# A change to a kernel

A Trainium2 kernel in Tile. Each change is traced through the code before it is run; then its result is given, and at the end why.

## The inputs

The reference program's inputs, by name, type and shape:

~~~text
x: float32 [8, 2048, 128]
adj: int32 [2048, 2048]
L0_gnn_W: float32 [128, 128]
L0_gnn_a: float32 [256, 1]
L0_gnn_node_weights: float32 [2048]
L0_gnn_node_bias: float32 [2048]
L0_gnn_ln_gamma: float32 [128]
L0_gnn_ln_beta: float32 [128]
L1_gnn_W_q: float32 [128, 128]
L1_gnn_W_k: float32 [128, 128]
L1_gnn_W_v: float32 [128, 128]
L1_gnn_W_o: float32 [128, 128]
L1_gnn_b_o: float32 [128]
L2_gnn_W_self: float32 [128, 128]
L2_gnn_b_self: float32 [128]
L2_gnn_W_neigh: float32 [128, 128]
L2_gnn_b_neigh: float32 [128]
L3_gnn_W: float32 [128, 128]
L3_gnn_a: float32 [256, 1]
~~~

## The kernel

This version passes the check below.

~~~python
import math
from contextlib import ExitStack
import concourse.bass as bass
import concourse.tile as tile
from concourse import mybir
from concourse.masks import make_identity
from concourse._compat import with_exitstack
F32 = mybir.dt.float32
BF16 = mybir.dt.bfloat16
FP8 = mybir.dt.float8e4
I8 = mybir.dt.int8
I32 = mybir.dt.int32
AF = mybir.ActivationFunctionType
ALU = mybir.AluOpType
AX = mybir.AxisListType
P = 128
EPS = 1e-5
ALPHA = 0.2
BIG = float(2.0**127)
HIGHEST = 3.0e38
UP = float(2.0**80)
NH = 4
HD = 32
@with_exitstack
def gnn_kernel(
    ctx: ExitStack,
    tc: tile.TileContext,
    x: bass.AP,
    adj: bass.AP,
    W0: bass.AP,
    a0: bass.AP,
    node_w: bass.AP,
    node_b: bass.AP,
    ln_g: bass.AP,
    ln_b: bass.AP,
    W_q: bass.AP,
    W_k: bass.AP,
    W_v: bass.AP,
    W_o: bass.AP,
    b_o: bass.AP,
    W_self: bass.AP,
    b_self: bass.AP,
    W_neigh: bass.AP,
    b_neigh: bass.AP,
    W3: bass.AP,
    a3: bass.AP,
    out: bass.AP,
):
    nc = tc.nc
    B, N, F = x.shape
    T = N // P
    G = T // 4
    assert F == P and N == 2048
    def pool(name, bufs, **kw):
        return ctx.enter_context(tc.tile_pool(name=name, bufs=bufs, **kw))
    const = pool("const", 1)
    xp = pool("xp", 12)
    kp = pool("kp", 5)
    qp = pool("qp", 2)
    ep = pool("ep", 4)
    tp = pool("tp", 5)
    op = pool("op", 1)
    mp = pool("mp", 4)
    mg = pool("mg", 2)
    mtp = pool("mtp", 3)
    bp = pool("bp", 1)
    h0p = pool("h0p", 1)
    sp2 = pool("sp2", 1)
    hp3 = pool("hp3", 4)
    cp = pool("cp", 6)
    gp = pool("gp", 5)
    abp = pool("abp", 2)
    hpp = pool("hpp", 1)
    sm = pool("sm", 3)
    sl = pool("sl", 8)
    dr = pool("dr", 1, space=bass.MemoryType.DRAM)
    dr2 = pool("dr2", 2, space=bass.MemoryType.DRAM)
    ps4 = pool("ps4", 1, space=bass.MemoryType.PSUM)
    ps1 = pool("ps1", 2, space=bass.MemoryType.PSUM)
    psa = pool("psa", 1, space=bass.MemoryType.PSUM)
    psg = pool("psg", 1, space=bass.MemoryType.PSUM)
    count = [0]
    def new(pool_, tag, s, shape, dt=F32):
        count[0] += 1
        return pool_.tile(list(shape), dt, tag=tag, name=f"{s}_{count[0]}")
    def small(s, shape, dt=F32):
        return new(sl if s.startswith("ln_") else sm, s, s, shape, dt)
    def psum1(s, shape=(P, 4, P), dt=F32):
        return new(ps1, "ps1", s, shape, dt)
    def chunk(s):
        return new(cp, "c", s, (P, 512))
    def flat(t):
        return t.rearrange("p k f -> p (k f)")
    def bc_last(ap, n):
        return ap.unsqueeze(2).to_broadcast([ap.shape[0], ap.shape[1], n])
    def bc_mid(ap, n):
        return ap.unsqueeze(1).to_broadcast([ap.shape[0], n, ap.shape[1]])
    def x_chunk(b, g):
        return x[b, g * 512 : (g + 1) * 512, :].rearrange("(t p) f -> p t f", p=P)
    xs = {}
    def load_x(b):
        ts = []
        for g in range(G):
            t = new(xp, "x", "x", (P, 4, F))
            nc.sync.dma_start(out=t, in_=x_chunk(b, g))
            ts.append(t)
        xs[b].extend(ts)
    ident = const.tile([P, P], F32, name="ident")
    make_identity(nc, ident)
    ident_bf = const.tile([P, P], BF16, name="ident_bf")
    nc.vector.tensor_copy(ident_bf, ident)
    stack = const.tile([P, HD], F32, name="stack")
    nc.vector.tensor_reduce(
        stack, ident.rearrange("p (g d) -> p d g", g=4), AX.X, ALU.add
    )
    neg_half = const.tile([P, T], F32, name="neg_half")
    nc.gpsimd.memset(neg_half, -0.5)
    def load_w(name, ap):
        t = const.tile([P, P], F32, name=name)
        nc.scalar.dma_start(out=t, in_=ap)
        return t
    def load_row(name, ap):
        t = const.tile([P, P], F32, name=name)
        nc.scalar.dma_start(out=t, in_=ap.partition_broadcast(P))
        return t
    w0 = load_w("w0", W0)
    wq = load_w("wq", W_q)
    wk = load_w("wk", W_k)
    wv = load_w("wv", W_v)
    wo = load_w("wo", W_o)
    wself = load_w("wself", W_self)
    wneigh = load_w("wneigh", W_neigh)
    w3 = load_w("w3", W3)
    gam = load_row("gam", ln_g)
    bet = load_row("bet", ln_b)
    bo1 = load_row("bo1", b_o)
    bself = load_row("bself", b_self)
    bneigh = load_row("bneigh", b_neigh)
    nc.vector.tensor_scalar(bo1, bo1, -1.0, None, ALU.add)
    NR = 2 * T + 4
    rows = const.tile([NR, P], F32, name="rows")
    nc.scalar.dma_start(out=rows[0:T], in_=node_w.rearrange("(t p) -> t p", p=P))
    nc.scalar.dma_start(out=rows[T : 2 * T], in_=node_b.rearrange("(t p) -> t p", p=P))
    nc.scalar.dma_start(out=rows[2 * T : 2 * T + 2], in_=a0.rearrange("(c f) o -> c (f o)", c=2))
    nc.scalar.dma_start(out=rows[2 * T + 2 : NR], in_=a3.rearrange("(c f) o -> c (f o)", c=2))
    cols = const.tile([P, NR], F32, name="cols")
    pcol = psum1("pcol", (P, NR))
    nc.tensor.transpose(pcol, rows, ident[:NR, :NR])
    nc.vector.tensor_copy(cols, pcol)
    nw1 = const.tile([P, T], F32, name="nw1")
    nc.vector.tensor_scalar(nw1, cols[:, 0:T], 1.0, None, ALU.add)
    nb = cols[:, T : 2 * T]
    a12_0 = cols[:, 2 * T : 2 * T + 2]
    a12_3 = cols[:, 2 * T + 2 : NR]
    w3T = const.tile([P, P], F32, name="w3T")
    pw3 = psum1("pw3", (P, P))
    nc.tensor.transpose(pw3, w3, ident)
    nc.vector.tensor_copy(w3T, pw3)
    wa3 = const.tile([P, 2], F32, name="wa3")
    pwa = psum1("pwa", (P, 2))
    nc.tensor.matmul(pwa, w3, a12_3, start=True, stop=True)
    nc.vector.tensor_copy(wa3, pwa)
    GROUPS = [(0, 3), (3, 3), (6, 3), (9, 3), (12, 2), (14, 2)]
    pm_all = [dr.tile([P, N], I8, tag=f"pm{it}", name=f"pm_all{it}") for it in range(T)]
    mt_all = [dr.tile([P, T, 512], FP8, tag=f"mt{g}", name=f"mt_all{g}") for g in range(G)]
    mg_all = [
        dr.tile([P, T, n * P], FP8, tag=f"mg{k}", name=f"mg_all{k}")
        for k, (_, n) in enumerate(GROUPS)
    ]
    dv_all = [dr.tile([P, 512], F32, tag=f"dv{g}", name=f"dv_all{g}") for g in range(G)]
    hb_all = [dr.tile([P, 4, P], F32, tag=f"hb{g}", name=f"hb_all{g}") for g in range(G)]
    class Steps(list):
        def add(self, weight, *fns):
            self.append((weight, fns))
        def skewed(self, n, stages, weight):
            for step in range(n + len(stages) - 1):
                fns = [
                    (lambda f=stages[s], i=step - s: f(i))
                    for s in reversed(range(len(stages)))
                    if 0 <= step - s < n
                ]
                self.add(weight * max(len(fns) / len(stages), 0.5), *fns)
        @property
        def weight(self):
            return sum(w for w, _ in self)
    def run(fns):
        for f in fns:
            f()
    def merged(a, b, share=1.0):
        out = Steps()
        wa, wb = a.weight, b.weight
        done = 0.0
        k = 0
        for w, fns in a:
            out.add(w, *fns)
            done += w
            gone = sum(v for v, _ in b[:k])
            while k < len(b) and gone / wb < done / wa / share:
                out.add(*((b[k][0],) + tuple(b[k][1])))
                gone += b[k][0]
                k += 1
        for w, fns in b[k:]:
            out.add(w, *fns)
        return out
    def norm_stages(src, dst, relu=False):
        st = {}
        def stats(g):
            s = small("ln_s", (P, 4, 6))
            mv = small("ln_mv", (P, 4, 2))
            t = src(g)
            for k in range(4):
                nc.vector.bn_stats(s[:, k, :], t[:, k, :])
            for k in range(4):
                nc.vector.bn_aggr(mv[:, k, :], s[:, k, :])
            ve = small("ln_ve", (P, 4))
            nc.vector.tensor_scalar(ve, mv[:, :, 1], EPS, None, ALU.add)
            st[g] = (mv, ve)
        def root(g):
            mv, ve = st[g]
            r = small("ln_r", (P, 4))
            nc.gpsimd.tensor_tensor(r, ve, neg_half[:, 0:4], ALU.pow)
            st[g] = (mv, r)
        def apply(g):
            mv, r = st.pop(g)
            t, d = src(g), dst(g)
            for k in range(4):
                nc.vector.tensor_scalar(
                    d[:, k, :], t[:, k, :], mv[:, k, 0:1], r[:, k : k + 1],
                    ALU.subtract, ALU.mult,
                )
        def shift(g):
            mv, r = st[g]
            m = small("ln_m", (P, 4))
            nc.vector.scalar_tensor_tensor(m, mv[:, :, 0], -1.0, r, ALU.mult, ALU.mult)
            st[g] = (m, r)
        def apply_relu(g):
            m, r = st.pop(g)
            t, d = src(g), dst(g)
            for k in range(4):
                nc.scalar.activation(
                    d[:, k, :], t[:, k, :], AF.Relu, bias=m[:, k : k + 1], scale=r[:, k : k + 1]
                )
        return [stats, root, shift, apply_relu] if relu else [stats, root, apply]
    def turn(src, dst, func=AF.Copy):
        pt = psum1("ptr")
        for k in range(4):
            nc.tensor.transpose(pt[:, k, :], src[:, k, 0:P], ident)
        nc.scalar.activation(dst, flat(pt), func)
    def rows_times(srcT, w, name):
        pt = psum1(name)
        for k in range(4):
            nc.tensor.matmul(pt[:, k, :], srcT[:, k * P : (k + 1) * P], w, start=True, stop=True)
        return pt
    def along_free(col, pt):
        for k in range(col.shape[1]):
            nc.tensor.transpose(pt[:, k, :], col[:, k : k + 1].to_broadcast([P, P]), ident)
    def gat_scores(st, g, hT, a12):
        if g == 0:
            st["s1"] = small("s1", (P, T))
            st["s2"] = small("s2", (P, T))
            st["s2a"] = small("s2a", (P, T))
            st["s2n"] = small("s2n", (P, T))
        c = slice(4 * g, 4 * g + 4)
        pc = psum1("psc", (P, 4, 2))
        for k in range(4):
            nc.tensor.matmul(pc[:, k, :], hT[:, k * P : (k + 1) * P], a12, start=True, stop=True)
        nc.vector.tensor_copy(st["s1"][:, c], pc[:, :, 0])
        nc.vector.tensor_copy(st["s2"][:, c], pc[:, :, 1])
        nc.vector.tensor_scalar(st["s2a"][:, c], st["s2"][:, c], ALPHA, None, ALU.mult)
        nc.vector.tensor_scalar(st["s2n"][:, c], st["s2"][:, c], -1.0 / UP, None, ALU.mult)
    def gat_rows(st, g):
        if g == 0:
            st["s2b"] = new(sp2, "s2b", "s2b", (P, N))
        pt = psum1("ps2b")
        along_free(st["s2n"][:, 4 * g : 4 * g + 4], pt)
        nc.scalar.copy(st["s2b"][:, g * 512 : (g + 1) * 512], flat(pt))
    def gat_maximum(st, it):
        if st.get("mn") is None:
            st["mn"] = small("mn", (P, T))
        pm = new(mg, "pm", "pmg", (P, N), I8)
        nc.sync.dma_start(out=pm, in_=pm_all[it])
        dump = new(op, "dump", "dump", (P, N), BF16)
        nc.vector.tensor_tensor_reduce(
            dump, st["s2b"], pm, UP, HIGHEST, ALU.add, ALU.min, st["mn"][:, it : it + 1]
        )
    def gat_loop(st, finish, maxima):
        steps = Steps()
        gr = {}
        def fetch(k):
            i0, n = GROUPS[k]
            gr[k] = {"mt": [], "e": {}}
        def fetch_mask(k, half):
            i0, n = GROUPS[k]
            t = new(mtp, "mt", "mg", (P, 8, n * P), FP8)
            nc.sync.dma_start(out=t, in_=mg_all[k][:, half * 8 : half * 8 + 8, :])
            gr[k]["mt"].append(t)
        def maximum(k, q):
            i0, n = GROUPS[k]
            if maxima and q < n:
                gat_maximum(st, i0 + q)
        def shifts(k):
            i0, n = GROUPS[k]
            s1 = st["s1"][:, i0 : i0 + n]
            u = small("gu", (P, 3))[:, 0:n]
            nc.vector.tensor_tensor(u, s1, st["mn"][:, i0 : i0 + n], ALU.subtract)
            m = small("gm", (P, 3))[:, 0:n]
            nc.vector.scalar_tensor_tensor(m, u, ALPHA, u, ALU.mult, ALU.max)
            ca = small("ca", (P, 3))[:, 0:n]
            nc.vector.tensor_tensor(ca, s1, m, ALU.subtract)
            cb = small("cb", (P, 3))[:, 0:n]
            nc.vector.scalar_tensor_tensor(cb, s1, ALPHA, m, ALU.mult, ALU.subtract)
            gr[k]["ca"], gr[k]["cb"] = ca, cb
        def spread(k, c):
            n = GROUPS[k][1]
            pt = psum1("pab", (P, n, P))
            along_free(gr[k]["c" + c], pt)
            t = new(abp, c, c, (P, n * P))
            nc.scalar.copy(t, flat(pt))
            gr[k][c] = t
        def ahead(k):
            if k >= len(GROUPS):
                return []
            return [
                [lambda: fetch(k), lambda: maximum(k, 0)],
                [lambda: fetch_mask(k, 0), lambda: maximum(k, 1)],
                [lambda: maximum(k, 2)],
                [lambda: shifts(k)],
                [lambda: spread(k, "a")],
                [lambda: spread(k, "b")],
            ]
        def low(k, jp):
            n = GROUPS[k][1]
            if jp == 2:
                fetch_mask(k, 1)
            e = new(gp, "ge", "ge", (P, 2, n * P))
            gr[k]["e"][jp] = e
            for c in range(2):
                j = 2 * jp + c
                nc.scalar.activation(
                    e[:, c, :], gr[k]["b"], AF.Identity, bias=st["s2a"][:, j : j + 1]
                )
        def high(k, jp):
            e = gr[k]["e"][jp]
            for c in range(2):
                j = 2 * jp + c
                nc.vector.scalar_tensor_tensor(
                    e[:, c, :], gr[k]["a"], st["s2"][:, j : j + 1], e[:, c, :], ALU.add, ALU.max
                )
        def exps(k, jp):
            e = gr[k]["e"][jp]
            nc.scalar.activation(e, e, AF.Exp)
        def masked(k, jp):
            e = gr[k]["e"][jp]
            mt = gr[k]["mt"][jp // 4][:, (2 * jp) % 8 : (2 * jp) % 8 + 2, :]
            nc.vector.scalar_tensor_tensor(e, mt, BIG, e, ALU.mult, ALU.min)
        def product(k, jp):
            n = GROUPS[k][1]
            if jp == 0:
                gr[k]["acc"] = new(psg, "g", "gacc", (P, n, P + 1))
            e = gr[k]["e"].pop(jp)
            for c in range(2):
                j = 2 * jp + c
                for q in range(n):
                    nc.tensor.matmul(
                        gr[k]["acc"][:, q, :],
                        e[:, c, q * P : (q + 1) * P],
                        st["haug"][:, j, :],
                        start=(j == 0 and q == 0),
                        stop=(j == T - 1),
                        skip_group_check=True,
                    )
        def ended(k, jp):
            if jp != T // 2 - 1:
                return
            i0, n = GROUPS[k]
            acc = gr[k]["acc"]
            rec = small("grec", (P, 3))[:, 0:n]
            nc.vector.reciprocal(rec, acc[:, :, P])
            finish(i0, n, acc, rec)
            del gr[k]
        for fns in ahead(0):
            steps.add(2.0, *fns)
        items = []
        for k in range(len(GROUPS)):
            items += [(k, jp) for jp in range(T // 2)] + [None]
        stages = [low, high, exps, masked, product, ended]
        nxt = []
        for step in range(len(items) + len(stages) - 1):
            fns = []
            if step < len(items) and items[step]:
                k, jp = items[step]
                if jp == 0:
                    nxt = ahead(k + 1)
                if 0 < jp <= len(nxt):
                    fns += nxt[jp - 1]
            for s in reversed(range(len(stages))):
                if 0 <= step - s < len(items) and items[step - s]:
                    fns.append(lambda f=stages[s], a=items[step - s]: f(*a))
            steps.add(2.6, *fns)
        return steps
    def layer0_ahead(b):
        st, h, hT, h2T = {}, {}, {}, {}
        def load(g):
            h[g] = new(hp3, "h", "h", (P, 4, P))
            nc.sync.dma_start(out=h[g], in_=x_chunk(b, g))
        def weigh(g):
            for k in range(4):
                t = 4 * g + k
                nc.gpsimd.tensor_scalar(
                    h[g][:, k, :], h[g][:, k, :], nw1[:, t : t + 1], nb[:, t : t + 1],
                    ALU.mult, ALU.add,
                )
        def turned(g):
            hT[g] = chunk("h0T")
            turn(h.pop(g), hT[g])
        def project(g):
            if g == 0:
                st["haug"] = new(h0p, "h0", "haug", (P, T, P + 1))
                nc.gpsimd.memset(st["haug"][:, :, P : P + 1], 1.0)
            pt = rows_times(hT.pop(g), w0, "ph")
            nc.scalar.copy(st["haug"][:, 4 * g : 4 * g + 4, 0:P], pt)
        def hv(g):
            return st["haug"][:, 4 * g : 4 * g + 4, 0:P]
        def scale(g):
            nc.gpsimd.tensor_tensor(hv(g), hv(g), bc_mid(gam, 4), ALU.mult)
        def shift(g):
            nc.gpsimd.tensor_tensor(hv(g), hv(g), bc_mid(bet, 4), ALU.add)
        def turned2(g):
            h2T[g] = chunk("h0nT")
            turn(hv(g), h2T[g])
        steps = Steps()
        steps.skewed(
            G,
            [load]
            + norm_stages(lambda g: h[g], lambda g: h[g], relu=True)
            + [weigh, turned, project]
            + norm_stages(hv, hv)
            + [scale, shift, turned2, lambda g: gat_scores(st, g, h2T.pop(g), a12_0)],
            1.0,
        )
        return st, steps
    def layer0_maxima(st):
        steps = Steps()
        st["mn"] = None
        for g in range(G):
            steps.add(1.0, lambda g=g: gat_rows(st, g))
        for it in range(T):
            steps.add(1.0, lambda it=it: gat_maximum(st, it))
        return steps
    def layer0_loop(b, st):
        xb = xs[b]
        def finish(i0, n, acc, rec):
            hq = new(hpp, "hp", "hp", (P, 3, P))
            ex = new(hpp, "ex", "ex", (P, 3, P))
            for q in range(n):
                nc.vector.scalar_tensor_tensor(
                    hq[:, q, :], acc[:, q, 0:P], rec[:, q : q + 1], st["haug"][:, i0 + q, 0:P],
                    ALU.mult, ALU.add,
                )
            nc.scalar.activation(ex[:, 0:n, :], hq[:, 0:n, :], AF.Exp)
            for q in range(n):
                xg = xb[(i0 + q) // 4][:, (i0 + q) % 4, :]
                nc.vector.scalar_tensor_tensor(xg, ex[:, q, :], 1.0, xg, ALU.min, ALU.add)
                nc.vector.scalar_tensor_tensor(xg, hq[:, q, :], 0.0, xg, ALU.max, ALU.add)
        return gat_loop(st, finish, False)
    attn, ready = {}, {}
    def before_attention(b):
        xb = xs[b]
        h, hT = {}, {}
        qd = [new(dr2, f"qd{g}", "qd", (P, 512)) for g in range(G)]
        kd = [new(dr2, f"kd{g}", "kd", (P, 512)) for g in range(G)]
        vd = [new(dr2, f"vd{g}", "vd", (NH, P, 4, HD)) for g in range(G)]
        attn[b] = (qd, kd, vd)
        ready[b] = 0
        def hdst(g):
            if g not in h:
                h[g] = new(hp3, "h", "h", (P, 4, P))
            return h[g]
        def turned(g):
            hT[g] = chunk("h1T")
            turn(h.pop(g), hT[g], AF.Relu)
            nc.gpsimd.tensor_tensor(xb[g], xb[g], bc_mid(bo1, 4), ALU.add)
        def project(g):
            pq = psum1("pq", (P, 512))
            nc.tensor.matmul(pq, wq, hT[g], start=True, stop=True)
            qs = chunk("qs")
            nc.scalar.activation(qs, pq, AF.Copy, scale=-1.0 / (math.sqrt(HD) * UP))
            nc.sync.dma_start(out=qd[g], in_=qs)
            pk = psum1("pk", (P, 512))
            nc.tensor.matmul(pk, wk, hT[g], start=True, stop=True)
            kc = chunk("kc")
            nc.scalar.copy(kc, pk)
            nc.sync.dma_start(out=kd[g], in_=kc)
        def project_v(g):
            pv = rows_times(hT.pop(g), wv, "pv")
            vc = chunk("vc")
            nc.scalar.copy(
                vc.rearrange("p (h k d) -> p h k d", h=NH, k=4),
                pv.rearrange("p k (h d) -> p h k d", h=NH),
            )
            nc.sync.dma_start(
                out=vd[g].rearrange("h p k d -> p h (k d)"),
                in_=vc.rearrange("p (h c) -> p h c", h=NH),
            )
            ready[b] += 1
        steps = Steps()
        steps.skewed(
            G,
            norm_stages(lambda g: xb[g], hdst) + [turned, project, project_v],
            1.0,
        )
        return steps
    def layer2(b):
        xb = xs[b]
        st, h = {}, {}
        hd = [new(dr2, f"hd{g}", "hd", (P, 512)) for g in range(G)]
        def hdst(g):
            if g not in h:
                h[g] = new(hp3, "h", "h", (P, 4, P))
            return h[g]
        def part0(g):
            if g == 0:
                st["hm"] = new(bp, "big", "hm", (P, T, 3, P), BF16)
            t = chunk("h2T")
            turn(h[g], t, AF.Relu)
            nc.sync.dma_start(out=hd[g], in_=t)
            nc.scalar.activation(st["hm"][:, 4 * g : 4 * g + 4, 0, :], h[g], AF.Relu)
        def rest0(g):
            nc.vector.scalar_tensor_tensor(
                h[g], h[g], 0.0, st["hm"][:, 4 * g : 4 * g + 4, 0, :], ALU.max, ALU.subtract
            )
        def part1(g):
            nc.scalar.copy(st["hm"][:, 4 * g : 4 * g + 4, 1, :], h[g])
        def rest1(g):
            nc.vector.tensor_tensor(
                st["hm"][:, 4 * g : 4 * g + 4, 2, :], h[g],
                st["hm"][:, 4 * g : 4 * g + 4, 1, :], ALU.subtract,
            )
            del h[g]
        steps = Steps()
        steps.skewed(
            G,
            norm_stages(lambda g: xb[g], hdst) + [part0, rest0, part1, rest1],
            4.0,
        )
        def fetch(g, half):
            t = new(mtp, "mt", "mt", (P, 8, 512), FP8)
            nc.sync.dma_start(out=t, in_=mt_all[g][:, half * 8 : half * 8 + 8, :])
            st["mt", g, half] = t
        def gather(g, q):
            if q == 0:
                st["pa"] = new(psg, "g", "pagg", (P, 512))
            for j in range(2 * q, 2 * q + 2):
                for s in range(3):
                    nc.tensor.matmul(
                        st["pa"],
                        st["hm"][:, j, s, :],
                        st["mt", g, j // 8][:, j % 8, :],
                        start=(j == 0 and s == 0),
                        stop=(j == T - 1 and s == 2),
                        skip_group_check=True,
                    )
        def mean(g):
            dv = chunk("dv")
            nc.sync.dma_start(out=dv, in_=dv_all[g])
            st["hT"] = chunk("h2T")
            nc.sync.dma_start(out=st["hT"], in_=hd[g])
            st["ag"] = chunk("agT")
            nc.vector.tensor_tensor(st["ag"], st["pa"], dv, ALU.mult)
        def combine(g):
            pt = psum1("pn")
            for k in range(4):
                c = slice(k * P, (k + 1) * P)
                nc.tensor.matmul(pt[:, k, :], st["hT"][:, c], wself, start=True, stop=False)
                nc.tensor.matmul(pt[:, k, :], st["ag"][:, c], wneigh, start=False, stop=True)
            hb = chunk("hb")
            nc.sync.dma_start(out=hb, in_=flat(hb_all[g]))
            y = chunk("y")
            nc.vector.tensor_tensor(y, flat(pt), hb, ALU.add)
            xg = flat(xb[g])
            nc.vector.scalar_tensor_tensor(xg, y, 0.0, xg, ALU.max, ALU.add)
        agg = Steps()
        agg.add(0.3, lambda: fetch(0, 0))
        for g in range(G):
            for q in range(8):
                fns = []
                if q == 1:
                    fns.append(lambda g=g: fetch(g, 1))
                if q == 4 and g + 1 < G:
                    fns.append(lambda g=g: fetch(g + 1, 0))
                if q == 2 and g:
                    fns.append(lambda g=g: combine(g - 1))
                fns.append(lambda g=g, q=q: gather(g, q))
                agg.add(0.3, *fns)
            agg.add(0.3, lambda g=g: mean(g))
        agg.add(1.0, lambda: combine(G - 1))
        return steps, agg
    def layer3(b):
        xb = xs[b]
        st, h, hT = {}, {}, {}
        def hdst(g):
            if g not in h:
                h[g] = new(hp3, "h", "h", (P, 4, P))
            return h[g]
        def turned(g):
            hT[g] = chunk("h3T")
            turn(h.pop(g), hT[g], AF.Relu)
        def project(g):
            if g == 0:
                st["haug"] = new(bp, "big", "haug", (P, T, P + 1))
                nc.gpsimd.memset(st["haug"][:, :, P : P + 1], 1.0)
            pt = rows_times(hT[g], w3T, "ph3")
            nc.scalar.copy(st["haug"][:, 4 * g : 4 * g + 4, 0:P], pt)
        pre = Steps()
        pre.skewed(
            G,
            norm_stages(lambda g: xb[g], hdst)
            + [turned, project, lambda g: gat_scores(st, g, hT.pop(g), wa3)],
            1.0,
        )
        for g in range(G):
            pre.add(1.0, lambda g=g: gat_rows(st, g))
        def finish(i0, n, acc, rec):
            for q in range(n):
                it = i0 + q
                xg = xb[it // 4][:, it % 4, :]
                nc.vector.scalar_tensor_tensor(
                    xg, acc[:, q, 0:P], rec[:, q : q + 1], xg, ALU.mult, ALU.add
                )
                if it % 4 == 3:
                    g = it // 4
                    nc.sync.dma_start(
                        out=out[b, g * 512 : (g + 1) * 512, :].rearrange("(t p) f -> p t f", p=P),
                        in_=xb[g],
                    )
        return pre, gat_loop(st, finish, True)
    pending = []
    ks_t, vv_t, masks = {}, {}, {}
    def heads(b, hh):
        assert ready[b] == G
        qd, kd, vd = attn[b]
        r = slice(hh * HD, (hh + 1) * HD)
        k = new(kp, "ks", "ks", (P, 512))
        v = new(kp, "vv", "vv", (P, T, HD))
        for g in range(G):
            nc.sync.dma_start(out=k[g * HD : (g + 1) * HD, :], in_=kd[g][r, :])
            nc.sync.dma_start(out=v[:, 4 * g : 4 * g + 4, :], in_=vd[g][hh])
        ks_t[b, hh], vv_t[b, hh] = k, v
    def queries(b, ib, hh):
        t = new(qp, "qr", "qr", (P, 256))
        src = attn[b][0][ib // 2][hh * HD : (hh + 1) * HD, (ib % 2) * 256 : (ib % 2) * 256 + 256]
        for g in range(4):
            nc.sync.dma_start(out=t[g * HD : (g + 1) * HD, :], in_=src)
        return t
    def mask_rows(b, it):
        t = new(mp, "pm", "pm", (P, N), I8)
        nc.sync.dma_start(out=t, in_=pm_all[it])
        masks[b, it] = t
    def scores(blk, t):
        b, hh = blk["b"], blk["hh"]
        sc = new(ps4, "ps4", "sc", (P, N))
        for g in range(4):
            r = slice(g * HD, (g + 1) * HD)
            nc.tensor.matmul(
                sc[:, g * 512 : (g + 1) * 512],
                blk["q"][r, t * P : (t + 1) * P],
                ks_t[b, hh][r, :],
                start=True,
                stop=True,
            )
        blk["sc"] = sc
    def masked_scores(blk, t):
        b = blk["b"]
        e = new(ep, "e", "e", (P, N))
        nc.vector.tensor_tensor_reduce(
            e, blk["sc"], masks[b, 2 * blk["ib"] + t], UP, HIGHEST, ALU.add, ALU.min,
            blk["mn"][:, t : t + 1],
        )
        blk["e"].append(e)
    def exponentials(blk, t):
        c = 2 * (blk["hh"] % 2) + t
        nc.scalar.activation(
            blk["e"][t], blk["e"][t], AF.Exp, scale=-1.0, bias=blk["mn"][:, t : t + 1],
            accum_out=blk["pair"]["sum"][:, c : c + 1],
        )
    def turned(blk, q):
        pt = psum1("pt", (P, 2, 2, P))
        for c in range(2):
            for t in range(2):
                j = 2 * q + c
                nc.tensor.transpose(pt[:, c, t, :], blk["e"][t][:, j * P : (j + 1) * P], ident)
        blk["pt", q] = pt
    def copied(blk, q):
        eT = new(tp, "eT", "eT", (P, 2, 256))
        nc.scalar.copy(eT, blk.pop(("pt", q)).rearrange("p c t n -> p c (t n)"))
        blk["eT"][q] = eT
    def values(blk, w):
        pair = blk["pair"]
        if "acc" not in pair:
            pair["acc"] = new(psa, "acc", "acc", (P, 2, 256))
        for g in range(4):
            j = 4 * w + g
            nc.tensor.matmul(
                pair["acc"][g * HD : (g + 1) * HD, blk["hh"] % 2, :],
                vv_t[blk["b"], blk["hh"]][:, j, :],
                blk["eT"][j // 2][:, j % 2, :],
                start=(w == 0),
                stop=(w == T // 4 - 1),
                skip_group_check=True,
            )
    def finished(blk):
        pair, ib, b = blk["pair"], blk["ib"], blk["b"]
        h0 = blk["hh"] - 1
        def copy():
            pair["oT"] = new(op, "oT", "oT", (P, 512))
            nc.scalar.copy(pair["oT"], flat(pair["acc"]))
        def gather():
            po = psum1("po", (P, 2, 2, HD))
            for h in range(2):
                for t in range(2):
                    o = h * 256 + t * P
                    nc.tensor.matmul(
                        po[:, h, t, :], pair["oT"][:, o : o + P], stack, start=True, stop=True
                    )
            rec = small("arec", (P, 4))
            nc.vector.reciprocal(rec, pair["sum"])
            if h0 == 0:
                blk["ao"]["t"] = new(op, "ao", "ao", (P, 2, P))
            ao = blk["ao"]["t"]
            nc.vector.tensor_tensor(
                ao[:, :, h0 * HD : (h0 + 2) * HD].rearrange("p t (h d) -> p h t d", h=2),
                po,
                rec.rearrange("p (h t) -> p h t", h=2).unsqueeze(3).to_broadcast([P, 2, 2, HD]),
                ALU.mult,
            )
        def back():
            pt = psum1("pao", (P, 2, P))
            for t in range(2):
                nc.tensor.transpose(pt[:, t, :], blk["ao"]["t"][:, t, :], ident)
            pair["aoT"] = new(op, "aoT", "aoT", (P, 256))
            nc.scalar.copy(pair["aoT"], flat(pt))
        def add():
            pw = psum1("pwo", (P, 2, P))
            for t in range(2):
                nc.tensor.matmul(
                    pw[:, t, :], pair["aoT"][:, t * P : (t + 1) * P], wo, start=True, stop=True
                )
            k = 2 * (ib % 2)
            xg = xs[b][ib // 2][:, k : k + 2, :]
            nc.vector.tensor_tensor(xg, pw, xg, ALU.add)
        return [copy, gather] + ([back, add] if h0 == 2 else [])
    blocks = [(b, ib, hh) for b in range(B) for ib in range(N // 256) for hh in range(NH)]
    SUB = 12
    state = {"copy": None, "old": None, "older": None, "ahead": None, "pair": None, "ao": None}
    def block_steps(n):
        blk = {"e": [], "eT": {}}
        def begin():
            if n < len(blocks):
                b, ib, hh = blocks[n]
                blk.update(b=b, ib=ib, hh=hh)
                if n == 0:
                    for t in range(2):
                        mask_rows(0, t)
                    heads(0, 0)
                    state["ahead"] = queries(b, ib, hh)
                blk["q"] = state["ahead"]
                blk["mn"] = small("amn", (P, 2))
                if hh % 2 == 0:
                    state["pair"] = {"sum": small("asum", (P, 4))}
                blk["pair"] = state["pair"]
                if hh == 0:
                    state["ao"] = {}
                blk["ao"] = state["ao"]
            else:
                blk["none"] = True
            state["new"] = blk
        def prefetch():
            if n + 1 < len(blocks):
                b, ib, hh = blocks[n + 1]
                if (b, hh) not in ks_t:
                    heads(b, hh)
                state["ahead"] = queries(b, ib, hh)
                if hh in (2, 3) and (ib < N // 256 - 1 or b + 1 < B):
                    b2, i2 = (b, ib + 1) if ib < N // 256 - 1 else (b + 1, 0)
                    mask_rows(b2, 2 * i2 + hh - 2)
        def real(k):
            return state[k] is not None and "none" not in state[k]
        def sub(t, s):
            def go():
                if t == 0 and s == 0:
                    begin()
                old, older = state["old"], state["older"]
                if s == 0:
                    if n < len(blocks):
                        scores(blk, t)
                if s == 1 and t == 0 and real("older"):
                    values(older, T // 4 - 1)
                if s == 1 and t == 1 and real("old"):
                    values(old, 1)
                if s == 5 and real("old"):
                    values(old, 2 * t)
                if 1 <= s <= 4 and real("old"):
                    turned(old, 4 * t + s - 1)
                if state["copy"]:
                    state["copy"]()
                    state["copy"] = None
                if 1 <= s <= 4 and real("old"):
                    state["copy"] = lambda: copied(old, 4 * t + s - 1)
                if s == 1 and n < len(blocks):
                    masked_scores(blk, t)
                if t == 0 and s == 1:
                    prefetch()
                if t == 0 and s == 1 and real("older") and older["hh"] % 2 == 1:
                    pending.extend(finished(older))
                elif pending:
                    pending.pop(0)()
                if s == 5:
                    if n < len(blocks):
                        exponentials(blk, t)
                    if t == 1:
                        state["older"], state["old"] = old, blk
            return go
        return [sub(t, s) for t in range(2) for s in range(6)]
    nsum = const.tile([P, T], F32, name="nsum")
    def mask_steps():
        steps = Steps()
        st = {}
        def one(it):
            at = new(ep, "e", "adj", (P, N), I32)
            nc.sync.dma_start(out=at, in_=adj[it * P : (it + 1) * P, :])
            nb01 = new(mtp, "mt", "nb01", (P, N), BF16)
            nc.vector.tensor_scalar(nb01, at, 0.0, None, ALU.is_gt)
            pmt = new(mp, "pm", "pmt", (P, N), I8)
            nc.scalar.activation(
                pmt, nb01, AF.Copy, scale=-64.0, bias=64.0, accum_out=nsum[:, it : it + 1]
            )
            nc.sync.dma_start(out=pm_all[it], in_=pmt)
            if it % 4 == 0:
                st["m"] = new(bp, "big", "mst", (P, T, 512), FP8)
            c = (it % 4) * P
            for g in range(T // 8):
                pt = psum1("pmask", (P, 8, P), BF16)
                for k in range(8):
                    jt = g * 8 + k
                    nc.tensor.transpose(pt[:, k, :], nb01[:, jt * P : (jt + 1) * P], ident_bf)
                dst = st["m"][:, g * 8 : (g + 1) * 8, c : c + P]
                if g == 0:
                    nc.vector.tensor_copy(dst, pt, saturate=False)
                else:
                    nc.scalar.copy(dst, pt, saturate=False)
            if it % 4 == 3:
                nc.sync.dma_start(out=mt_all[it // 4], in_=st["m"])
                for k, (i0, n) in enumerate(GROUPS):
                    lo, hi = max(i0, it - 3), min(i0 + n, it + 1)
                    if lo < hi:
                        nc.sync.dma_start(
                            out=mg_all[k][:, :, (lo - i0) * P : (hi - i0) * P],
                            in_=st["m"][:, :, (lo - it + 3) * P : (hi - it + 3) * P],
                        )
        for it in range(T):
            steps.add(5.0, lambda it=it: one(it))
        def degrees():
            cnt = const.tile([P, T], F32, name="cnt")
            nc.vector.tensor_scalar(cnt, nsum, -1.0 / 64.0, float(N), ALU.mult, ALU.add)
            has = const.tile([P, T], F32, name="has")
            nc.vector.tensor_scalar(has, cnt, 0.0, None, ALU.is_gt)
            deg = const.tile([P, T], F32, name="deg")
            nc.vector.tensor_scalar(deg, cnt, 1.0, None, ALU.max)
            dinv = const.tile([P, T], F32, name="dinv")
            nc.vector.reciprocal(dinv, deg)
            for g in range(G):
                pt = psum1("pdv")
                along_free(dinv[:, 4 * g : 4 * g + 4], pt)
                dv = chunk("dvs")
                nc.scalar.copy(dv, flat(pt))
                nc.sync.dma_start(out=dv_all[g], in_=dv)
                hb = new(hp3, "h", "hbs", (P, 4, P))
                for k in range(4):
                    nc.vector.scalar_tensor_tensor(
                        hb[:, k, :], bneigh, has[:, 4 * g + k : 4 * g + k + 1], bself,
                        ALU.mult, ALU.add,
                    )
                nc.sync.dma_start(out=hb_all[g], in_=hb)
        steps.add(5.0, degrees)
        return steps
    ENGINES = {
        mybir.EngineType.PE,
        mybir.EngineType.DVE,
        mybir.EngineType.Activation,
        mybir.EngineType.Pool,
    }
    with tc.manual_schedule(engines=ENGINES):
        st0, pre = layer0_ahead(0)
        xs[0] = []
        load_x(0)
        for _, fns in merged(mask_steps(), pre):
            run(fns)
        rest = Steps()
        rest.extend(layer0_maxima(st0))
        rest.extend(layer0_loop(0, st0))
        rest.extend(before_attention(0))
        for _, fns in rest:
            run(fns)
        mains = []
        for n in range(len(blocks) + 2):
            mains.extend(block_steps(n))
        per = SUB * NH * (N // 256)
        LAG = 2 * SUB + 8
        pos = [0]
        def work(side, end):
            first = pos[0]
            total, done, k = side.weight, 0.0, 0
            while pos[0] < end:
                mains[pos[0]]()
                pos[0] += 1
                want = total * (pos[0] - first) / (end - first)
                while k < len(side) and done <= want:
                    run(side[k][1])
                    done += side[k][0]
                    k += 1
            for _, fns in side[k:]:
                run(fns)
        sts = {}
        for b in range(B):
            side = Steps()
            if b >= 1:
                pre2, agg = layer2(b - 1)
                side.extend(pre2)
                pre3, loop3 = layer3(b - 1)
            else:
                agg = pre3 = loop3 = None
                sts[1], pre = layer0_ahead(1)
                side.extend(pre)
            if b + 1 < B:
                xs[b + 1] = []
                top = layer0_maxima(sts[b + 1])
                side.extend(merged(agg, top) if agg else top)
                side.add(0.0, lambda b=b: load_x(b + 1))
                loop0 = layer0_loop(b + 1, sts[b + 1])
                side.extend(merged(loop0, pre3) if pre3 else loop0)
                tail = before_attention(b + 1)
                if 0 < b < B - 2:
                    sts[b + 2], pre0 = layer0_ahead(b + 2)
                    tail.extend(pre0)
                if loop3:
                    side.extend(merged(loop3, tail, 0.8))
                else:
                    side.extend(tail)
            else:
                side.extend(agg + pre3 + loop3)
            if b == 0:
                work(side, per - SUB - 2)
                sts[2], side = layer0_ahead(2)
            work(side, (b + 1) * per + LAG if b + 1 < B else len(mains))
        assert not pending
        pre2, agg = layer2(B - 1)
        pre3, loop3 = layer3(B - 1)
        for _, fns in pre2 + agg + pre3 + loop3:
            run(fns)
_INS = [
    "x",
    "adj",
    "L0_gnn_W",
    "L0_gnn_a",
    "L0_gnn_node_weights",
    "L0_gnn_node_bias",
    "L0_gnn_ln_gamma",
    "L0_gnn_ln_beta",
    "L1_gnn_W_q",
    "L1_gnn_W_k",
    "L1_gnn_W_v",
    "L1_gnn_W_o",
    "L1_gnn_b_o",
    "L2_gnn_W_self",
    "L2_gnn_b_self",
    "L2_gnn_W_neigh",
    "L2_gnn_b_neigh",
    "L3_gnn_W",
    "L3_gnn_a",
]
_OUTS = [((8, 2048, 128), "float32")]
def kernel(**inputs):
    import numpy as _np
    import concourse.bacc as _bacc
    import concourse.tile as _tile
    from concourse import mybir as _mybir
    from concourse.bass_utils import run_bass_kernel_spmd as _run
    nc = _bacc.Bacc("TRN2", target_bir_lowering=False, num_devices=1)
    arrays, args = {}, []
    for name in _INS:
        a = _np.ascontiguousarray(inputs[name])
        arrays[f"in_{name}_dram"] = a
        args.append(
            nc.dram_tensor(
                f"in_{name}_dram", a.shape, _mybir.dt.from_np(a.dtype), kind="ExternalInput"
            ).ap()
        )
    for i, (shape, dtype) in enumerate(_OUTS):
        dt = _mybir.dt.from_np(_np.dtype(dtype))
        args.append(nc.dram_tensor(f"out_{i}_dram", shape, dt, kind="ExternalOutput").ap())
    with _tile.TileContext(nc) as tc:
        gnn_kernel(tc, *args)
    r = _run(nc, [arrays], core_ids=[0])
    got = tuple(r.results[0][f"out_{i}_dram"] for i in range(len(_OUTS)))
    return got[0]
~~~

## The check

Each version is built for the chip and then run in the instruction-level simulator with its race detector on. The run must end, and the outputs must be finite and agree with the reference within bounds. A version can fail by a data race, a semaphore race, a deadlock, NaN or inf, wrong values, a read of memory that it has not written, or a refusal by the build. The simulator fills memory that was never written with NaN and refuses most reads of bytes that still belong to an earlier tile. Tile gives a tile its slot at its first write; tiles of one tag take their slots in the order in which the code first writes them, while other ready work may be reordered; a deadlock over slots is found when the kernel is built.

## Change 1, to the kernel above

~~~diff
--- before.py
+++ after.py
@@ -678,10 +678,9 @@
         )
         blk["e"].append(e)
     def exponentials(blk, t):
-        c = 2 * (blk["hh"] % 2) + t
         nc.scalar.activation(
             blk["e"][t], blk["e"][t], AF.Exp, scale=-1.0, bias=blk["mn"][:, t : t + 1],
-            accum_out=blk["pair"]["sum"][:, c : c + 1],
+            accum_out=blk["ao"]["sum"][:, t, blk["hh"] : blk["hh"] + 1],
         )
     def turned(blk, q):
         pt = psum1("pt", (P, 2, 2, P))
@@ -709,46 +708,49 @@
                 skip_group_check=True,
             )
     def finished(blk):
-        pair, ib, b = blk["pair"], blk["ib"], blk["b"]
-        h0 = blk["hh"] - 1
+        pair, ib, b, ao = blk["pair"], blk["ib"], blk["b"], blk["ao"]
+        p = blk["hh"] // 2
         def copy():
-            pair["oT"] = new(op, "oT", "oT", (P, 512))
-            nc.scalar.copy(pair["oT"], flat(pair["acc"]))
+            ao[p] = new(op, f"oT{p}", "oT", (P, 512))
+            nc.scalar.copy(ao[p], flat(pair["acc"]))
+            if p == 1:
+                ao["rec"] = new(op, "rec", "rec", (P, 2, P))
+                nc.vector.reciprocal(
+                    ao["rec"].rearrange("p t (h d) -> p t h d", h=NH),
+                    ao["sum"].unsqueeze(3).to_broadcast([P, 2, NH, HD]),
+                )
         def gather():
-            po = psum1("po", (P, 2, 2, HD))
-            for h in range(2):
-                for t in range(2):
-                    o = h * 256 + t * P
-                    nc.tensor.matmul(
-                        po[:, h, t, :], pair["oT"][:, o : o + P], stack, start=True, stop=True
-                    )
-            rec = small("arec", (P, 4))
-            nc.vector.reciprocal(rec, pair["sum"])
-            if h0 == 0:
-                blk["ao"]["t"] = new(op, "ao", "ao", (P, 2, P))
-            ao = blk["ao"]["t"]
-            nc.vector.tensor_tensor(
-                ao[:, :, h0 * HD : (h0 + 2) * HD].rearrange("p t (h d) -> p h t d", h=2),
-                po,
-                rec.rearrange("p (h t) -> p h t", h=2).unsqueeze(3).to_broadcast([P, 2, 2, HD]),
-                ALU.mult,
-            )
+            ao["ps"] = new(psa, "acc", "po", (P, 2, 256))
+            for h in range(NH):
+                nc.tensor.matmul(
+                    ao["ps"][h * HD : (h + 1) * HD, 0, :],
+                    stack,
+                    ao[h // 2][:, (h % 2) * 256 : (h % 2) * 256 + 256],
+                    start=True,
+                    stop=True,
+                )
+            for t in range(2):
+                nc.tensor.transpose(
+                    ao["ps"][:, 1, t * P : (t + 1) * P],
+                    ao["rec"][:, t, :],
+                    ident,
+                )
+        def weigh():
+            rT = new(op, "rT", "rT", (P, 256))
+            nc.scalar.copy(rT, ao["ps"][:, 1, :])
+            ao["T"] = new(op, "aoT", "aoT", (P, 256))
+            nc.vector.tensor_tensor(ao["T"], ao["ps"][:, 0, :], rT, ALU.mult)
         def back():
-            pt = psum1("pao", (P, 2, P))
-            for t in range(2):
-                nc.tensor.transpose(pt[:, t, :], blk["ao"]["t"][:, t, :], ident)
-            pair["aoT"] = new(op, "aoT", "aoT", (P, 256))
-            nc.scalar.copy(pair["aoT"], flat(pt))
-        def add():
-            pw = psum1("pwo", (P, 2, P))
+            ao["pw"] = psum1("pwo", (P, 2, P))
             for t in range(2):
                 nc.tensor.matmul(
-                    pw[:, t, :], pair["aoT"][:, t * P : (t + 1) * P], wo, start=True, stop=True
+                    ao["pw"][:, t, :], ao["T"][:, t * P : (t + 1) * P], wo, start=True, stop=True
                 )
+        def add():
             k = 2 * (ib % 2)
             xg = xs[b][ib // 2][:, k : k + 2, :]
-            nc.vector.tensor_tensor(xg, pw, xg, ALU.add)
-        return [copy, gather] + ([back, add] if h0 == 2 else [])
+            nc.vector.tensor_tensor(xg, ao["pw"], xg, ALU.add)
+        return [copy, gather, weigh, back, add] if p == 1 else [copy]
     blocks = [(b, ib, hh) for b in range(B) for ib in range(N // 256) for hh in range(NH)]
     SUB = 12
     state = {"copy": None, "old": None, "older": None, "ahead": None, "pair": None, "ao": None}
@@ -766,10 +768,10 @@
                 blk["q"] = state["ahead"]
                 blk["mn"] = small("amn", (P, 2))
                 if hh % 2 == 0:
-                    state["pair"] = {"sum": small("asum", (P, 4))}
+                    state["pair"] = {}
                 blk["pair"] = state["pair"]
                 if hh == 0:
-                    state["ao"] = {}
+                    state["ao"] = {"sum": small("asum", (P, 2, NH))}
                 blk["ao"] = state["ao"]
             else:
                 blk["none"] = True
@@ -812,7 +814,7 @@
                     prefetch()
                 if t == 0 and s == 1 and real("older") and older["hh"] % 2 == 1:
                     pending.extend(finished(older))
-                elif pending:
+                if pending:
                     pending.pop(0)()
                 if s == 5:
                     if n < len(blocks):
@@ -909,17 +911,18 @@
         pos = [0]
         def work(side, end):
             first = pos[0]
-            total, done, k = side.weight, 0.0, 0
+            side = [(w / len(fns), f) for w, fns in side for f in fns]
+            total, done, k = sum(w for w, _ in side), 0.0, 0
             while pos[0] < end:
                 mains[pos[0]]()
                 pos[0] += 1
                 want = total * (pos[0] - first) / (end - first)
                 while k < len(side) and done <= want:
-                    run(side[k][1])
+                    side[k][1]()
                     done += side[k][0]
                     k += 1
-            for _, fns in side[k:]:
-                run(fns)
+            for _, f in side[k:]:
+                f()
         sts = {}
         for b in range(B):
             side = Steps()
@@ -943,7 +946,7 @@
                     sts[b + 2], pre0 = layer0_ahead(b + 2)
                     tail.extend(pre0)
                 if loop3:
-                    side.extend(merged(loop3, tail, 0.8))
+                    side.extend(merged(loop3, tail, 0.7))
                 else:
                     side.extend(tail)
             else:
~~~

### Trace

1. Hunks in order.
   - `exponentials`: `accum_out` moves to `ao["sum"][:, t, hh]`, shape (P, 2, 4).
   - `finished`: tags `oT0`, `oT1`, `rec`, `rT`, `aoT` in `op`; a second tile `po` under tag `acc` of `psa` (one buffer). `pwo` is now allocated in `back` and read in `add`. The list is five functions for p = 1, one for p = 0.
   - `begin`: `asum` is created once per four heads.
   - `sub`: `elif pending` becomes `if pending`.
   - `work`: side steps are split into single functions of equal weight share, so main subs can fall between functions of one step.
   - The `merged` share becomes 0.7.

2. Is `sum` complete before use? Heads 0..3 each write two columns, at s=5 of t=0 and t=1 in their block. The reciprocal runs in `copy` for p = 1, at s=1 of block n with older = n-2, hh = 3. All eight columns are written by then. `sm` holds three `asum` tiles, and a new one is made every four blocks. This closes.

3. New operands. `stack` [128,32] as lhsT and `ao[..]` [128,256] as rhs give 32 partitions × 256. Output partitions start at h*32, and each quadrant has one start. The transposes go to columns 256..511 of the same bank; their flag clears bits, not data, and nothing accumulates afterwards. This agrees with the Trainium skill's PSUM page. `weigh` copies rT to SBUF, so its multiply has only one PSUM input. The algebra is sound: row h*32+d of rT holds 1/sum of head h. `op` grows by about 3 KiB, which is small.

4. Does `po` fight with `acc`? For n ≡ 1 mod 4: s=1 runs values(older,3) and then `copy`; s=2 `gather`; s=3 `weigh` (last read of `po`). s=5 runs values(old,0), which first writes the next `acc`. For p = 0 the copy is at s=1 and the next pair's first write is at s=5. No overlap in order; this one closes.

5. Tag `ps1`, two slots. At s=4, t=0, `go` runs: `turned(old,3)` allocates pt3; the stored copy reads pt2; `state["copy"]` becomes copied(old,3); then `back` allocates `pwo`. At s=5 `state["copy"]()` reads pt3 on the scalar engine and `add` reads `pwo` on the vector engine. So across the side gap between s=4 and s=5 both slots are held. Their readers come later in program order, and PE, DVE, Activation and Pool are under `tc.manual_schedule`. Before the change only pt was held across a gap, because `add` allocated and read `pwo` inside one function.

6. What may a side function do there? A tile read by Activation alone can take `pwo`'s slot once DVE reaches `add`. A tile read by DVE alone can take pt3's slot once Activation reaches copied(3). If one gap holds a DVE-read tile and then an Activation-read tile, both exits close. Which functions land in these gaps has to be counted.

7. Gap positions: main index 12n+4 with n ≡ 1 mod 4, so `pos[0]` = 12n+5. For b=0 they are 65, 113, ..., 353 of 370, with weight 9+20+12+150.8+5 = 196.8 (the loop's last step has no functions). At 65 nothing starts (done is 35 against want 34.57). At 113 loop step 7, at 161 steps 16/17, at 209 step 26, at 257 step 36, at 305 step 46, at 353 step 56: none carries a `spread`. In the short second side, position 401 lands on layer-0 steps 11 and 12: scale, apply, root, stats, shift. No `ps1` there.

8. For b=1..5: first = 416+384(b-1), offsets 33, 81, ..., 369. Weight: layer2 21.143, merged(agg, top) 32.1, merged(loop0, pre3) 162.8+9, merged(loop3, tail) 162.8+14; total 401.843, 1.0465 per sub. Offset 33: gather and maxima. 81: product, masked, exps. 129: high, low, ended. 177: product, masked. 225: empty, since `spread` a starts at 234.04, before want(224) = 234.41. 273: low, ended, product. 321: ended, product; `spread` b starts at 334.843, just under want(320) = 334.869. 369: group 5, whose `nxt` is empty. No `ps1` tile is formed in any of these gaps.

9. For b=6 the tail has no layer0_ahead (`0 < b < B - 2` is false), so the total is 392.843 and the rate 1.02303. first = 2336.
   - Offset 81: window (81.84, 82.87]. pre3 step 3 starts at 82.343: `turned(0)`, apply(1), root(2), stats(3). Only one `ps1` tile, read by Activation; DVE can go on to `add`. It survives if any free slot is taken.
   - Offset 129: pos 2465, main index 2464 = 205·12+4; n=205, older 203 has hh=3 and old 204 is real. Window (130.948, 131.971].

10. Contents of that window. merged(loop0, pre3) begins at 53.243. After loop step 23, loop0 has done 74.4 of 165.4, and 74.4/165.4·9 = 4.048. pre3 stands at 4.0, so its eighth step is emitted at 53.243+78.4 = 131.643. With four groups and six stages, step 7 holds stage 5 of g=2 and stage 4 of g=3, in that order: `gat_scores(st, 2, ...)` then `project(3)`. Weight 0.5 splits into 0.25 each: starts 131.643 and 131.893, both at most 131.971. Both run in this gap.

11. Follow the queues. PE: psc matmuls, then ph3 matmuls, then values(old,0). DVE: tensor_copy from psc, later `add`. Activation: `nc.scalar.copy` from ph3, later copied(204,3). psc needs a slot. `pwo`'s is released by `add`, behind the psc read on DVE. pt3's is released by copied(3), behind the ph3 read on Activation; ph3 is behind psc on PE. Every exit waits on psc itself. This is a cycle over slots whichever free slot would be chosen.

12. Could reordering break it? The four engines are named in `ENGINES` for the manual schedule, so program order holds on each; its body is not printed. `go` and `work` fix the order shown.

13. Weighing: arithmetic, shapes and PSUM sharing of `acc` close. The fault is `pwo` left live across a side gap beside pt3, which at block 205 of batch 6 meets a DVE-read and an Activation-read tile. The margin in the count is 0.08, but the cycle needs only that placement. Slot cycles are found at build, so the forecast is that this version ends in a deadlock over the two `ps1` slots.

Verdict before the run: it deadlocks (chance of passing: 12 in 100).

### Result

The version deadlocked.

~~~text
DeadlockException: Deadlock detected!
Tile pmg_9346_41511 (needed by I-41512, InstDMACopy from kernel.py::281) is waiting for a slot of tag 'pm' of pool 'mg' (bufs=2); all of that tag's slots are held by pmg_9322_41432, pmg_9341_41497.
Tile pm_9198_40845 (needed by I-40846, InstDMACopy from kernel.py::657) is waiting for a slot of tag 'pm' of pool 'mp' (bufs=4); all of that tag's slots are held by pm_8878_39333, pm_8923_39541, pm_9048_40124, pm_9088_40321.
Tile mg_9100_40388 (needed by I-40389, InstDMACopy from kernel.py::295) is waiting for a slot of tag 'mt' of pool 'mtp' (bufs=3); all of that tag's slots are held by mg_8940_39621, mg_9018_39987, mg_9023_40016.
Tile qr_9087_40316 (needed by I-40317, InstDMACopy from kernel.py::653) is waiting for a slot of tag 'qr' of pool 'qp' (bufs=2); all of that tag's slots are held by qr_9007_39926, qr_9047_40119.
Tile psc_9065_40189 (needed by I-40190, InstMatmult from kernel.py::266) is waiting for a slot of tag 'ps1' of pool 'ps1' (bufs=2); all of that tag's slots are held by pt_9061_40176, pwo_9063_40183.
If the tiles on a line above must be live at the same time, raise bufs= for their tag or give some of them another tag.
  line 1004, in kernel: with _tile.TileContext(nc) as tc:
~~~

## Trying a fix

Steps 5, 10 and 11 found it: `psc_9065_40189` waits for tag `ps1` while `pt_9061_40176` and `pwo_9063_40183` hold both slots. The split of `back` from `add` keeps `pwo` across a side gap. Its read must follow its matmuls before any side function runs.

~~~diff
--- before.py
+++ after.py
@@ -747,9 +747,8 @@
                     ao["pw"][:, t, :], ao["T"][:, t * P : (t + 1) * P], wo, start=True, stop=True
                 )
-        def add():
             k = 2 * (ib % 2)
             xg = xs[b][ib // 2][:, k : k + 2, :]
             nc.vector.tensor_tensor(xg, ao["pw"], xg, ALU.add)
-        return [copy, gather, weigh, back, add] if p == 1 else [copy]
+        return [copy, gather, weigh, back] if p == 1 else [copy]
     blocks = [(b, ib, hh) for b in range(B) for ib in range(N // 256) for hh in range(NH)]
     SUB = 12
~~~

With the add at the end of `back`, only `pt` crosses the gap from s=4 to s=5, and every side function that takes a `ps1` tile also reads it, so the second slot always comes free in program order. No tile or space is added. The `xs` write moves one sub earlier, still after `weigh`. What remains is a fault the deadlock hid, such as a wrong value in the shared `po` bank; the trace's arithmetic makes that unlikely. Chance of passing: 89 in 100.

The patched version passed the check.

The pass confirms that reading `pwo` inside `back` cures the deadlock for the check; the patched version was not run on a chip. It adds no order beyond joining the two functions, and gives up the sub in which side functions could run between the `wo` products and their `add`. "must follow" is too strong: a place outside `ps1` for `pwo`, such as tag `acc`, would also avoid this cycle, untested.

## Why change 1 failed

A slot comes free only after its tile's last reader, and each engine named in `ENGINES` keeps code order; the message agrees with both. A tile held across a side gap is therefore safe only if any side work that needs its tag can still get a slot whose releasing read does not itself wait behind that work. Before the change, `add` allocated and read `pwo` in one function, which left the second slot to the side functions.

On a chip. The build stops while the instructions are being ordered, so no program exists and nothing reaches a chip.

The trace in hindsight. The forecast before the run was right, for the real cause. Steps 5, 10 and 11 decided it: two live slots, the side functions in the gap, and the queue cycle.

Step 12's doubt rested on the unprinted body of `manual_schedule`; the deadlock agrees with an order kept on each engine. Steps 2 to 4 named no second fault, and the patched version showed none in the check.

To carry over. When a change splits a tile's allocation and its last read into separately scheduled functions, count every tile of that tag live across the gap. Then check whether work placed there needs the same tag while the releasing reads sit behind it on in-order engines.
